# A change to a kernel

A Trainium2 kernel in raw Bass. Each change is traced through the code before it is run; then its result is given, and at the end why.

## The inputs

From the reference program:

~~~python
kernel_name = 'mk_adj_resnorm_d2_adj_r2_55b89d'
~~~

The reference program's inputs, by name, type and shape:

~~~text
x: float32 [8, 1024, 384]
adj: float32 [8, 1024, 1024]
L0_gnn_wq: float32 [384, 384]
L0_gnn_bq: float32 [384]
L0_gnn_wk: float32 [384, 384]
L0_gnn_bk: float32 [384]
L0_gnn_wv: float32 [384, 384]
L0_gnn_bv: float32 [384]
L0_gnn_wo: float32 [384, 384]
L0_gnn_bo: float32 [384]
L0_gnn_w1: float32 [384, 1536]
L0_gnn_b1: float32 [1536]
L0_gnn_w2: float32 [1536, 384]
L0_gnn_b2: float32 [384]
L0_gnn_alpha1: float32 [384]
L0_gnn_gamma1: float32 [384]
L0_gnn_alpha2: float32 [384]
L0_gnn_gamma2: float32 [384]
L1_gnn_Wq: float32 [384, 384]
L1_gnn_bq: float32 [384]
L1_gnn_Wk: float32 [384, 384]
L1_gnn_bk: float32 [384]
L1_gnn_Wv: float32 [384, 384]
L1_gnn_bv: float32 [384]
L1_gnn_beta: float32 []
~~~

## The kernel

This version passes the check below. Parts that the changes do not touch are left out, as marked.

~~~python
from contextlib import ExitStack
import concourse.bass as bass
from concourse import mybir
F32 = mybir.dt.float32
F32R = mybir.dt.float32r
ALU = mybir.AluOpType
ACT = mybir.ActivationFunctionType
P = 128
B, N, D = 8, 1024, 384
FF = 1536
QT = N // P
KT = D // P
CH = 512
NC = N // CH
TPC = CH // P
FT = FF // P
HEADS = (8, 12)
HD = (D // HEADS[0], D // HEADS[1])
GROUP = (2, 4)
VCOL = (64, 32)
RMS_EPS, LN_EPS = 1e-6, 1e-5
MASKED = -9e15
BIG = 3.0e38
STEPS = [QT * h for h in HEADS]
STEP0 = [0, STEPS[0]]
NSTEP = sum(STEPS)
GROUPS = [STEPS[l] // GROUP[l] for l in (0, 1)]
GROUP0 = [0, GROUPS[0]]
NGROUP = sum(GROUPS)
QK = 2 * KT
UNITS = ([("x", k, 0) for k in range(KT)] + [("qk", u, 0) for u in range(2)] + [("v", t, 0) for t in range(2)]
         + [("x", k, 1) for k in range(KT)] + [("v", 2, 0)] + [("qk", u, 1) for u in range(2)]
         + [("qk", 2, 0), ("qk", 2, 1), ("v", TPC - 1, 0)] + [("qk", u, c) for u in range(3, QK) for c in range(NC)]
         + [("v", t, 1) for t in range(TPC, QT)])
PROJ = len(UNITS)
SPLIT = PROJ - QT
VLATE = PROJ - TPC
LATE = (4, 3)
PE_LATE = ({-3: (0, 1), -1: (2, 3)}, {-3: (1,), -2: (2, 3)})
DVE_LATE = ({-2: (0, 1), -1: (2,), 0: (3,)}, {-3: (1,), -2: (2, 3)})
NEXT = KT + 2
TR = 2 * NC * KT
HU = NC * FT
LAST = 4
HIDDEN_AHEAD = 3
YS = HU - LAST - 1
ROOTS = 4 * QT
AHEAD = 3
TS = AHEAD + 1
PTS = 8
AS = 2
ADJ_USES = QT // AS
NORM_STEPS = (6, 10, 14)
NORM_LAST = (7, 8, 9)
def done(kind, i, c):
    return UNITS.index((kind, i, c)) + 1
def splits_through(n):
    return sum(kind != "v" for kind, _, _ in UNITS[0:n + 1])
def bank_of(l, n):
    if n >= VLATE - 2 * l:
        return (7, 4, 5, 6, 4, 7)[n - VLATE + 2] if l == 1 else (6, 4, 5, 7)[n - VLATE]
    return ((7, 4, 5, 6, 0, 1, 2, 3) if l == 1 else (2, 3, 0, 1, 4, 5, 6, 7))[n % 8]
def last_in_bank(l, n, bank):
    return max((m for m in range(n) if bank_of(l, m) == bank), default=None)
def head_tile(h):
    return h // (P // HD[1])
EXTRA = HEADS[0] - 2
TAIL = 64 - HD[0]
def pair_col(is_k, part, pair):
    return ((2 * is_k + part) * HEADS[0] // 2 + pair) * N
def stack_col(is_k, h):
    return (is_k * HEADS[1] + h) * N
STACK_ROWS = (((0, 0), (1, 32)), ((0, 0), (1, 64)))
SHIFTED_TO = (64, 32)
HELPED = (5, 12)
COPIES = ([(u, 1, (0, 1)) for u in range(QK)],
          [(u, c, (part,)) for c in range(NC) for part in range(2) for u in range(2)]
          + [(u, 1, (part,)) for u in range(2, QK) for part in range(2)])
BIASES = 2 * 4 + 2 + 2
def halved(layer, m):
    return layer == 1 and m == 0
def stack_dmas(layer, m, is_k):
    moves = []
    for c in range(NC if halved(layer, m) else 1):
        if layer == 0:
            for half in range(2):
                for part in range(2):
                    moves.append((64 * half + HD[0], TAIL, part, pair_col(is_k, part, HEADS[0] // 2 - 1),
                                  64 * half + TAIL * m, c))
        else:
            for j in range(P // HD[1]):
                for part, row in STACK_ROWS[is_k]:
                    moves.append((j * HD[1], HD[1], part, stack_col(is_k, m * (P // HD[1]) + j), row, c))
    return [move + (int((i + 1) * HELPED[0] // HELPED[1] > i * HELPED[0] // HELPED[1]),) for i, move in enumerate(moves)]
def stack_sem(layer, m, is_k):
    return 2 if (layer, m, is_k) == (1, KT - 1, 1) else is_k
def staged(layer, m, s, queue):
    tiles = [(l, i) for l in range(layer + 1) for i in range(KT if l < layer else m + 1)]
    return 16 * sum(d[-1] == queue for l, i in tiles for w in range(2) if stack_sem(l, i, w) == s
                    for d in stack_dmas(l, i, w))
def gnn_kernel(nc, x, adj, wq0, bq0, wk0, bk0, wv0, bv0, wo, bo, w1, b1, w2, b2, al1, ga1, al2, ga2,
               wq1, bq1, wk1, bk1, wv1, bv1, beta, out):
    with ExitStack() as ctx:
        def sb(name, shape, dt=F32, at=ctx):
            return at.enter_context(nc.sbuf_tensor(name, shape, dt))
        def sem(name):
            return ctx.enter_context(nc.semaphore(name))
        def dram(name, shape):
            return nc.dram_tensor(name, shape, F32, kind="Internal").ap()
        d_qk = dram("split_qk", [2, KT, 2, P, 2 * KT * P])
        d_v = dram("split_v", [2, P, 2 * KT * D])
        d_o = dram("split_o", [P, 2 * KT * D])
        d_ff = dram("split_ff", [FT, P, 2 * 2 * KT * P])
        X = sb("X", [P, QT, D])
        O = sb("O", [P, QT, D])
        V = sb("V", [P, QT, D])
# ... lines 117 to 126 left out
        OT = sb("OT", [P, 2, P])
# ... lines 128 to 134 left out
        arena = sb("arena", [P, 24 * N], F32R)
# ... lines 136 to 138 left out
        wv = sb("wv", [P, 2, KT, D], F32R, proj)
# ... lines 140 to 142 left out
        PT = sb("PT", [P, PTS, QT, P], at=attn)
        T = sb("T", [P, TS, N], at=attn)
        sb("below_wqk", [P, P + P], at=attn)
        maskt = sb("maskt", [P, N], at=attn)
        A = sb("A", [P, AS, N], at=attn)
# ... lines 148 to 156 left out
        ps = ctx.enter_context(nc.psum_tensor("ps", [P, 8, CH], F32))
        def f32(ap):
            return ap.bitcast(F32)
# ... lines 160 to 174 left out
        x_in = [sem(f"x_in{t}") for t in range(QT)]
        wqk_in = [sem(f"wqk_in{i}") for i in range(4)]
        wv_in = sem("wv_in")
        proj_ready = sem("proj_ready")
        proj_hi = sem("proj_hi")
        proj_done = sem("proj_done")
        stacked = [[sem(f"stacked_{w}_{e}") for w in ("q", "k", "last")] for e in ("sync", "gpsimd")]
        shifted = [sem("shifted_q"), sem("shifted_k")]
        adj_in = [sem(f"adj_in{i}") for i in range(AS)]
        mask_step = sem("mask_step")
        mask_ready = sem("mask_ready")
        scores_ready = sem("scores_ready")
        sum_ready = sem("sum_ready")
# ... lines 188 to 227 left out
        def rows(w):
            return w.rearrange("(k p) n -> p k n", p=P)
        PIECES = []
# ... lines 231 to 241 left out
        PW = 2 * KT * D
        EARLY = 3
        LATER = [6, *range(7, len(PIECES)), 3, 4, 5]
        IN_START = 2
        def split_at():
            return arena[:, 16 * N + KT * D:16 * N + KT * D + PW]
        def third_unit(i):
            return arena[:, 20 * N + i * 2 * KT * P:20 * N + (i + 1) * 2 * KT * P]
        def raw_at(i):
            return raw[i] if i < EARLY else R0[:]
        def split_view(i, part):
            s = split_at()
            kind = PIECES[i][3]
            if kind == "cols":
                return s.rearrange("p (m h k c) -> p h k m c", m=KT, h=2, k=KT)[:, part]
            if kind == "rows":
                return s.rearrange("p (h k n) -> p h k n", h=2, k=KT)[:, part]
            return s.rearrange("p (f h n) -> p h f n", f=KT, h=2)[:, part]
        def raw_view(i):
            v = raw_at(i)
            if PIECES[i][3] == "cols":
                return v.rearrange("p (k m c) -> p k m c", k=KT, m=KT)
            return v.rearrange("p (k n) -> p k n", k=KT)
# ... lines 265 to 278 left out
        def piece_outs(i):
            return len(PIECES[i][2])
        EARLY_OUT = 16 * sum(piece_outs(i) for i in range(EARLY))
        def later_out_through(k):
            return 16 * sum(piece_outs(i) for i in LATER[0:k + 1])
        def stack(is_k, h):
            c = stack_col(is_k, h)
            return arena[0:96, c:c + N]
        def half_rows(is_k, part, h):
            r, c = 64 * (h % 2), pair_col(is_k, part, h // 2)
            return arena[r:r + HD[0], c:c + N]
        def v_cols(layer, h):
            return slice(h * HD[layer], (h + 1) * HD[layer])
        def last_of_group(layer, s):
            return s < STEPS[layer] and s % GROUP[layer] == GROUP[layer] - 1
        def wait_alone(eng, sem_, value):
            eng.wait_ge(sem_, value)
            eng.sem_inc(waits_passed, 1)
        def unit_weights(sp, l, u):
            sp.dma_start(f32(wqk[:, u % 4, :]), d_qk[l, u // 2, u % 2]).then_inc(wqk_in[u % 4], 16)
        def first_weights(sp, l, units):
            for u in units:
                if u < 2:
                    unit_weights(sp, l, u)
            sp.dma_start(f32(wv[:]).rearrange("p h k n -> p (h k n)"), d_v[l]).then_inc(wv_in, 16)
            for u in units:
                if u >= 2:
                    unit_weights(sp, l, u)
        def store_and_next(sp, b, t):
            sp.wait_ge(x_free, b * QT + t + 1)
            nb = (b + 1) % B
            sp.dma_start(X[:, t, :], x[nb, t * P:(t + 1) * P, :]).then_inc(x_in[t], 16)
            sp.wait_ge(out_ready, b * QT + t + 1)
            sp.dma_start(out[b, t * P:(t + 1) * P, :], O[:, t, :]).then_inc(out_done[t], 16)
        def copy_stacks(eng, b, l, u, chunk, parts, mine):
            m, is_k = u // 2, u % 2
            cols = slice(chunk * CH, (chunk + 1) * CH) if halved(l, m) else slice(0, N)
            n = done("qk", u, chunk)
            if parts == (0,):
                wait_alone(eng, proj_hi, b * 2 * SPLIT + l * SPLIT + splits_through(n - 1))
            else:
                wait_alone(eng, proj_done, b * 2 * PROJ + l * PROJ + n)
            for row, n, part, col, at, c, queue in stack_dmas(l, m, is_k):
                if queue == mine and part in parts and (c == chunk or not halved(l, m)):
                    eng.dma_start(f32(arena[at:at + n, col + cols.start:col + cols.stop]),
                                  f32(staging(l, u, part)[row:row + n, cols])
                                  ).then_inc(stacked[queue][stack_sem(l, m, is_k)], 16)
        def shift_unit(copy, u):
            is_k, at = u % 2, SHIFTED_TO[u % 2]
            for j in range(P // HD[1]):
                col = stack_col(is_k, u // 2 * (P // HD[1]) + j)
                mm = copy(arena[at:at + HD[1], col:col + N], f32(staging(1, u, 0)[j * HD[1]:(j + 1) * HD[1], :]))
            mm.then_inc(shifted[is_k], 1)
        def wait_stacks(eng, b, l, m, is_k):
            for s in (is_k,) if stack_sem(l, m, is_k) == is_k else (is_k, 2):
                for queue in range(2):
                    eng.wait_ge(stacked[queue][s], b * staged(1, KT - 1, s, queue) + staged(l, m, s, queue))
        def o_space(i):
            return O[:].rearrange("p t n -> p (t n)")[:, i * N:(i + 1) * N]
        def staging(l, u, part):
            if l != 1:
                return arena[:, pair_col(u % 2, part, u // 2):pair_col(u % 2, part, u // 2) + N]
            if u != QK - 1:
                return stg[:, u % 2, part, :]
            return o_space(2 * part).bitcast(F32R)
        def adj_rows(l, t):
            return o_space(1) if l == 1 and t == 0 else A[:, (t + 1 - l) % AS, :]
        def t_slot(l, s):
            if l == 0:
                return T0[:, s % TS, :]
            return PT[:, 2 + s, :, :].rearrange("p k q -> p (k q)") if s < 2 else T[:, s % TS, :]
        def pt_slot(i):
            return (i + PTS // 2) % PTS
        def acts_b(l, i):
            return i % 4 == 1 if l == 1 else i % 2 == 1
        def scores_at(l, i):
            ahead = ((3,), (3, 4), (), (3,))[i % 4] if l == 1 else (AHEAD,)
            return [i + a for a in ahead if i + a < STEPS[l]]
        def exps_at(l, i):
            ahead = ((2,), (2, 3), (), (2,))[i % 4] if l == 1 and i >= 0 else (2,)
            return [i + a for a in ahead if i + a < STEPS[l]]
        def products_at(l, i):
            g = (i - l) // GROUP[l] - 1
            return g if (i - l) % GROUP[l] == 0 and 0 <= g < GROUPS[l] else None
        def t_bank(i, part):
            return 4 + (2 * i + part) % 3
        def pt_half(l, i, part):
            dst, src = PT[:, pt_slot(i), :, :], ps[:, t_bank(i, part), :]
            if l == 0:
                return dst[:, :, part * 64:part * 64 + 64], src.rearrange("p (k q) -> p k q", k=QT)
            return dst[:, part * 4:part * 4 + 4, :], src.rearrange("p (k q) -> p k q", k=4)
        def evacs_b(l, i, by):
            return sum(acts_b(l, j) == by for j in range(i))
        def wait_evac_b(eng, b, l, i, by):
            count = sum(evacs_b(l_, STEPS[l_], by) for l_ in (0, 1))
            eng.wait_ge(pt_evacB[by], b * count + l * evacs_b(0, STEPS[0], by) + evacs_b(l, i, by))
        def copied_at(l, i):
            G = GROUP[l]
            return i // G - 1 if G < i < STEPS[l] + G and i % G == G - 1 else None
        def scaled_at(l, i):
            return copied_at(l, i - l)
        def rms(link, b, idx, t, gain):
            nc.vector.wait_ge(rms_ready, b * 2 * QT + idx + 1)
            link(nc.vector.scalar_tensor_tensor(out=O[:, t, :], in0=O[:, t, :], scalar=stat[:, t, 2:3], in1=gain,
                                                op0=ALU.mult, op1=ALU.mult))
        def row_stats(src, t):
            nc.vector.bn_stats(stat[:, t, 4:10], src).then_inc(stats_step, 1)
        def row_variance(b, idx, t):
            wait_alone(nc.vector, stats_step, b * 2 * QT + idx + 1)
            nc.vector.bn_aggr(stat[:, t, 10:12], stat[:, t, 4:10]).then_inc(var_ready, 1)
        def norms_at(i):
            tiles = [(t, NORM_LAST if t == QT - 1 else NORM_STEPS) for t in range(QT)]
            return [(t, part) for t, after in tiles for part in range(3) if i == (t + 1) * HEADS[1] - 1 + after[part]]
        def layer_norm(b, src, dst, idx, t):
            nc.vector.wait_ge(ln_ready, b * 2 * QT + idx + 1)
            return nc.vector.tensor_scalar(dst, src, stat[:, t, 10:11], stat[:, t, 12:13], ALU.subtract, ALU.mult)
        def inverse_root(pool, b, n, src, eps, dst):
            nc.gpsimd.tensor_tensor(src, src, eps, ALU.add).then_inc(root_step, 1)
            pool.wait_ge(root_step, b * ROOTS + n)
            return nc.gpsimd.tensor_tensor(dst, src, powc, ALU.pow)
        def lo_tr(dve, b, k):
            c, kt = k % (NC * KT) // KT, k % KT
            dve.wait_ge(tr_hi, b * TR + k + 1)
            dve.tensor_tensor(xT1[:, c, 1, kt, :], ps[:, tr_bank(k), :], f32(xT1[:, c, 0, kt, :]), ALU.subtract
                              ).then_inc(tr_lo, 1)
        def tail_sum(dve, b, t):
            dve.wait_ge(pre2_ready, b * QT + t + 1)
            dve.wait_ge(y_rows, b * QT + t + 1)
            dve.tensor_tensor(O[:, t, :], ps[:, t % TPC, 0:D], O[:, t, :], ALU.add).then_inc(res_ready, 1)
        def tail_norms(dve, b, link, t):
            rms(link, b, QT + t, t, al2_b)
            dve.wait_ge(pool_step, b * QT + t + 1)
            link(dve.tensor_tensor(O[:, t, :], O[:, t, :], X[:, t, :], ALU.add))
            row_stats(O[:, t, :], t)
            row_variance(b, t, t)
        def tail_end(dve, b, t):
            layer_norm(b, O[:, t, :], X[:, t, :], t, t).then_inc(x_ready, 1)
        def lo_unit(dve, b, l, n):
            kind, i, c = UNITS[n]
            src, sl = ps[:, bank_of(l, n), :], slice(c * CH, (c + 1) * CH)
            if kind == "v":
                dve.wait_ge(proj_ready, b * 2 * PROJ + l * PROJ + n + 1)
                dve.tensor_tensor(V[:, i, :], src[:, 0:D], bvb[:, l, :], ALU.add).then_inc(proj_done, 1)
                return
            splits = sum(kind_ != "v" for kind_, _, _ in UNITS[0:n + 1])
            dve.wait_ge(proj_hi, b * 2 * SPLIT + l * SPLIT + splits)
            if kind == "x":
                dve.tensor_tensor(xT[:, 1, i, sl], src, f32(xT[:, 0, i, sl]), ALU.subtract).then_inc(proj_done, 1)
            else:
                m, is_k = i // 2, i % 2
                if (l, i, c) == (1, QK - 1, 0):
                    dve.wait_ge(mask_ready, b * QT + 1)
                dve.scalar_tensor_tensor(
                    out=staging(l, i, 1)[:, sl], in0=src, scalar=bqk[:, l % 2, is_k, m:m + 1],
                    in1=f32(staging(l, i, 0)[:, sl]), op0=ALU.add, op1=ALU.subtract).then_inc(proj_done, 1)
        def feed_forward(b, link):
            dve = nc.vector
# ... lines 436 to 438 left out
            def x1(t):
                rms(link, b, t, t, al1_b)
                dve.tensor_tensor(O[:, t, :], O[:, t, :], ga1_b, ALU.add).then_inc(x1_ready, 1)
# ... lines 442 to 475 left out
        def tr_bank(k):
            if k < NC * KT:
                return k
            return (7, 0, 1)[k % KT] if k < NC * KT + KT else 7
        def ao_bank(t):
            return (6 + t) % 8
        def transposed_unit(pe, k):
            c, kt = k % (NC * KT) // KT, k % KT
            for j in range(TPC):
                mm = pe.transpose(ps[:, tr_bank(k), j * P:(j + 1) * P], O[:, c * TPC + j, kt * P:(kt + 1) * P], ident[:])
            mm.then_inc(tr_ready, 1)
        block = ctx.enter_context(nc.Block())
        @block.sync
        def _(sp):
# ... lines 490 to 493 left out
            for i in range(EARLY):
                sp.wait_ge(w_lo, i + 1)
                if i == 2:
                    sp.dma_start(d_v[0], f32(wv[:]).rearrange("p h k n -> p (h k n)")).then_inc(split_out, 16)
                else:
                    for m in range(KT):
                        src = wqk[:, 2 * m + i, :] if m < 2 else third_unit(i)
                        sp.dma_start(d_qk[0, m, i], f32(src)).then_inc(split_out, 16)
            with nc.Fori(0, B, engines=[sp.engine], hint_back_edge=True) as b:
                for l in (0, 1):
                    if l == 1:
                        wait_alone(sp, later_out, later_out_through(len(LATER) - 1))
                        sp.wait_ge(ao_ready, b * QT + QT)
                        first_weights(sp, l, range(4))
                        sp.wait_ge(x_ready, b * QT + QT)
                        sp.dma_start(adj_rows(l, 0), adj[b, 0:P, :]).then_inc(adj_in[0], 16)
                    for u, c, parts in COPIES[l]:
                        copy_stacks(sp, b, l, u, c, parts, 0)
                        if u + 4 < QK and c == 1 and 1 in parts:
                            if l == 0:
                                wait_alone(sp, split_out, EARLY_OUT)
                            sp.wait_ge(proj_ready, b * 2 * PROJ + l * PROJ + done("qk", u, 1))
                            unit_weights(sp, l, u + 4)
                        if u == 3 and 1 in parts:
                            sp.dma_start(adj_rows(l, l), adj[b, l * P:(l + 1) * P, :]).then_inc(adj_in[l], 16)
                    for t in range(1 + l, QT):
                        if t >= AS:
                            sp.wait_ge(sum_ready, b * NSTEP + STEP0[l] + (t - AS + 1) * HEADS[l])
                        sp.dma_start(adj_rows(l, t), adj[b, t * P:(t + 1) * P, :]).then_inc(adj_in[t % AS], 16)
                        if l == 1 and t >= 3:
                            store_and_next(sp, b, t - 3)
                    if l == 0:
                        wait_alone(sp, later_out, later_out_through(0))
                        sp.wait_ge(sum_ready, b * NSTEP + STEPS[0])
                        sp.dma_start(f32(wos[:]).rearrange("p h k n -> p (h k n)"), d_o).then_inc(wo_in, 16)
                        wait_alone(sp, later_out, later_out_through(len(LATER) - 1))
                        sp.wait_ge(scores_ready, b * NSTEP + STEPS[0])
                        for f in range(FT):
                            w = 2 * half
                            sp.dma_start(f32(arena[:, f * w:(f + 1) * w]), d_ff[f]).then_inc(ff_in[f], 16)
                    else:
                        store_and_next(sp, b, QT - 3)
                        wait_alone(sp, mask_ready, b * QT + QT)
                        wait_alone(sp, sum_ready, b * NSTEP + NSTEP - HEADS[1])
                        for u in range(2):
                            unit_weights(sp, 0, u)
# ... lines 540 to 546 left out
            for i in range(4):
                sp.wait_ge(wqk_in[i], 16 * (2 * B * (2 if i < 2 else 1) + 1))
            sp.wait_ge(wv_in, 16 * (2 * B + 1))
            for t in range(QT):
                sp.wait_ge(x_in[t], 16 * (B + 1))
        @block.gpsimd
        def _(pool):
            nc.gpsimd.memset(ident[:], 0.0).then_inc(ident_zero, 1)
            pool.wait_ge(ident_zero, 1)
            nc.gpsimd.affine_select(out=ident[:], in_=ident[:], compare_op=ALU.not_equal, fill=1.0, base=0,
# ... lines 557 to 577 left out
            def step(ins):
                steps[0] += 1
                ins.then_inc(later_step, 1)
                wait_alone(pool, later_step, steps[0])
            def fetch(k):
                pool.dma_start(R0[:].rearrange("p (k n) -> p k n", k=KT), PIECES[LATER[k]][0]).then_inc(later_in, 16)
# ... lines 584 to 605 left out
            pool.wait_ge(bias_in, 16 * BIASES)
            nc.gpsimd.tensor_tensor(ga2_b, ga2_b, bo_b, ALU.subtract).then_inc(pconst_ready, 1)
            pool.wait_ge(pconst_ready, 4)
            pool.wait_ge(split_out, EARLY_OUT)
            def one_pass(b, first):
                for u, c, parts in COPIES[0]:
                    copy_stacks(pool, b, 0, u, c, parts, 1)
                for t in range(QT):
                    nc.gpsimd.tensor_tensor(X[:, t, :], X[:, t, :], bo_b, ALU.add).then_inc(xbo_ready, 1)
                if first:
                    for k in range(IN_START, len(LATER)):
# ... lines 617 to 621 left out
                for t in range(QT):
                    nc.gpsimd.tensor_tensor(X[:, t, :], X[:, t, :], ga2_b, ALU.add).then_inc(pool_step, 1)
                for t in range(QT):
                    pool.wait_ge(tr_ready, b * TR + NC * KT + (t // TPC + 1) * KT)
                    nc.gpsimd.tensor_tensor(O[:, t, :], O[:, t, :], b2_b, ALU.add).then_inc(pre2_ready, 1)
                n = QT
                for c in range(NC):
# ... lines 629 to 633 left out
                        n += 1
                        pool.wait_ge(var_ready, b * 2 * QT + t + 1)
                        inverse_root(pool, b, n, stat[:, t, 11:12], epsl, stat[:, t, 12:13]).then_inc(ln_ready, 1)
                def mask(t):
                    rows_, m = adj_rows(1, t), maskt[:]
                    if t == 1:
                        pool.wait_ge(proj_ready, b * 2 * PROJ + PROJ + done("qk", QK - 1, 1))
                    pool.wait_ge(mask_ready, b * QT + t)
                    wait_alone(pool, adj_in[t % AS], b * 32 * ADJ_USES + 16 * (ADJ_USES + t // AS + 1))
                    nc.gpsimd.tensor_scalar(m, rows_, 0.0, MASKED, ALU.is_le, ALU.mult).then_inc(mask_step, 1)
                    wait_alone(pool, mask_step, b * 2 * (QT - 1) + 2 * t - 1)
                    nc.gpsimd.tensor_scalar(rows_, rows_, betac[:, 0:1], None, ALU.mult).then_inc(mask_step, 1)
                    pool.wait_ge(mask_step, b * 2 * (QT - 1) + 2 * t)
                    nc.gpsimd.tensor_tensor(rows_, rows_, m, ALU.add).then_inc(mask_ready, 1)
                for u, c, parts in COPIES[1]:
                    copy_stacks(pool, b, 1, u, c, parts, 1)
                for t in range(1, QT + 2):
                    if t < QT:
                        mask(t)
                    if t >= 2:
                        pool.wait_ge(norm_done, b * NGROUP + GROUP0[1] + (t - 1) * (HEADS[1] // GROUP[1]))
                        nc.gpsimd.tensor_tensor(O[:, t - 2, :], O[:, t - 2, :], X[:, t - 2, :], ALU.add).then_inc(x_free, 1)
                        pool.wait_ge(var_ready, b * 2 * QT + QT + t - 1)
                        inverse_root(pool, b, 3 * QT + t - 1, stat[:, t - 2, 11:12], epsl,
# ... lines 658 to 662 left out
        def _(act):
            scaled = 0
            for i in range(EARLY):
                act.wait_ge(raw_in[i], 16)
                if PIECES[i][1] is not None:
                    nc.scalar.mul(raw[i], raw[i], PIECES[i][1]).then_inc(w_scaled, 1)
                    scaled += 1
                    act.wait_ge(w_scaled, scaled)
                for dst, src in split_parts(i, 0):
                    mm = nc.scalar.copy(dst, src)
                mm.then_inc(w_hi, 1)
            act.wait_ge(bias_in, 16 * BIASES)
            for l in (0, 1):
                nc.scalar.mul(bqk[:, l, 0, :], bqk[:, l, 0, :], float(HD[l]) ** -0.5).then_inc(w_scaled, 1)
            act.wait_ge(w_scaled, scaled + 2)
            def hi_unit(b, l, n):
                kind, i, c = UNITS[n]
                if kind == "v":
                    return
                act.wait_ge(proj_ready, b * 2 * PROJ + l * PROJ + n + 1)
                src, sl = ps[:, bank_of(l, n), :], slice(c * CH, (c + 1) * CH)
                if kind == "x":
                    nc.scalar.copy(xT[:, 0, i, sl], src).then_inc(proj_hi, 1)
                else:
                    m, is_k = i // 2, i % 2
                    if l == 1 and c == 0 and 0 < i // 2 and i != QK - 1:
                        wait_stacks(act, b, l, m - 1, is_k)
                        act.wait_ge(shifted[is_k], b * KT + m)
                    nc.scalar.activation(staging(l, i, 0)[:, sl], src, ACT.Identity,
                                         bias=bqk[:, l % 2, is_k, m:m + 1]).then_inc(proj_hi, 1)
                    if l == 1 and c == 1 and not is_k:
                        act.wait_ge(proj_hi, b * 2 * SPLIT + l * SPLIT + splits_through(n))
                        shift_unit(nc.scalar.copy, i)
            for n in range(NEXT):
                hi_unit(0, 0, n)
            def hi_tr(b, k):
                act.wait_ge(tr_ready, b * TR + k + 1)
                nc.scalar.copy(xT1[:, k % (NC * KT) // KT, 0, k % KT, :], ps[:, tr_bank(k), :]).then_inc(tr_hi, 1)
            with nc.Fori(0, B, engines=[act.engine], hint_back_edge=True) as b:
                for l in (0, 1):
# ... lines 703 to 705 left out
                    for i in range(-2, n + GROUP[l] + 2):
                        g = copied_at(l, i)
                        if g is not None:
                            act.wait_ge(pv_ready, b * NGROUP + GROUP0[l] + g + 1)
                            if g >= 2:
                                act.wait_ge(ob_ready, b * NGROUP + GROUP0[l] + g - 1)
                            nc.scalar.copy(OT[:, g % 2, :], ps[:, 7, 0:P]).then_inc(ot_evac, 1)
                        if i == n:
# ... lines 714 to 720 left out
                        if 0 <= i < n:
                            act.wait_ge(pt_ready, b * 2 * NSTEP + 2 * (STEP0[l] + i) + 1)
                            if i >= PTS:
                                act.wait_ge(pv_ready, b * NGROUP + GROUP0[l] + (i - PTS) // GROUP[l] + 1)
                            if l == 1 and i == PTS // 2:
                                for q in range(2):
                                    wait_stacks(act, b, l, KT - 1, q)
                            nc.scalar.copy(*pt_half(l, i, 0)).then_inc(pt_evacA, 1)
                            if acts_b(l, i):
                                act.wait_ge(pt_ready, b * 2 * NSTEP + 2 * (STEP0[l] + i) + 2)
                                nc.scalar.copy(*pt_half(l, i, 1)).then_inc(pt_evacB[1], 1)
                        for s in exps_at(l, i):
                            t, h = s // HEADS[l], s % HEADS[l]
                            act.wait_ge(sum_ready, b * NSTEP + STEP0[l] + s + 1)
                            nc.scalar.activation(t_slot(l, s), t_slot(l, s), ACT.Exp, bias=nmax[:, t, h:h + 1],
                                                 scale=-1.0, accum_out=rsum[:, t, h:h + 1]).then_inc(exp_ready, 1)
                    if l == 0:
                        def square(idx, t):
                            act.wait_ge(res_ready, b * 2 * QT + idx + 1)
                            if idx >= 1:
                                act.wait_ge(sq_ready, b * 2 * QT + idx)
                            nc.scalar.activation(sq, O[:, t, :], ACT.Square, scale=float(D) ** -0.5,
                                                 accum_out=stat[:, t, 0:1]).then_inc(sq_ready, 1)
# ... lines 744 to 750 left out
                        for k in range(HU):
# ... lines 752 to 754 left out
                            if k >= 2:
                                act.wait_ge(h_lo, b * HU + k - 1)
                            nc.scalar.activation(hs[:, k % 2, :], bank, ACT.Silu, bias=b1c[:, f:f + 1]).then_inc(silu_ready, 1)
                            if k >= LAST:
                                if k - LAST == FT - 1:
                                    act.wait_ge(y_rows, b * QT + TPC)
                                else:
                                    act.wait_ge(y_step, b * YS + k - LAST + 1 - (k - LAST >= FT))
                            nc.scalar.activation(hT[:, k % LAST, 0, :], bank, ACT.Silu, bias=b1c[:, f:f + 1]).then_inc(h_hi, 1)
                            if 2 <= k < 2 + KT:
# ... lines 765 to 772 left out
        def _(dve):
# ... lines 774 to 784 left out
            LINKS = QT * 3 + 1
            with nc.Fori(0, B, engines=[dve.engine], hint_back_edge=True) as b:
                chain = [0]
                def link(ins):
                    chain[0] += 1
                    ins.then_inc(dve_step, 1)
                    dve.wait_ge(dve_step, b * LINKS + chain[0])
                for l in (0, 1):
                    for n in range(KT if l else NEXT, PROJ - LATE[l]):
                        lo_unit(dve, b, l, n)
                        if l == 1 and UNITS[n][0] == "qk" and UNITS[n][2] == 1:
                            if UNITS[n][1] % 2:
                                dve.wait_ge(proj_hi, b * 2 * SPLIT + l * SPLIT + splits_through(n))
                                shift_unit(dve.tensor_copy, UNITS[n][1])
                        if l == 1 and n == PROJ - QT:
                            dve.wait_ge(adj_in[0], b * 32 * ADJ_USES + 16 * (ADJ_USES + 1))
                            link(dve.tensor_scalar(o_space(2), adj_rows(1, 0), 0.0, MASKED, ALU.is_le, ALU.mult))
                            dve.scalar_tensor_tensor(out=adj_rows(1, 0), in0=adj_rows(1, 0), scalar=betac[:, 0:1],
                                                     in1=o_space(2), op0=ALU.mult, op1=ALU.add).then_inc(mask_ready, 1)
                    n = STEPS[l]
                    G, hd, vc = GROUP[l], HD[l], VCOL[l]
                    for i in range(-AHEAD, n + 1 + max(G, NORM_LAST[-1])):
# ... lines 807 to 816 left out
                        for s in scores_at(l, i):
# ... lines 818 to 820 left out
                                    dve.wait_ge(mask_ready, b * QT + t + 1)
                                else:
                                    dve.wait_ge(adj_in[t % AS], b * 32 * ADJ_USES + 16 * (t // AS + 1))
                            if s >= TS:
                                dve.wait_ge(pt_ready, b * 2 * NSTEP + 2 * (STEP0[l] + s - TS) + 2)
                            if l == 1 and s == 0:
                                wait_stacks(dve, b, 1, 1, 1)
                            wait_alone(dve, scores_ready, b * NSTEP + STEP0[l] + s + 1)
                            nc.vector.tensor_tensor_reduce(
                                t_slot(l, s).rearrange("p (a n) -> p a n", a=2), ps[:, 2 * (s % 2):2 * (s % 2) + 2, :],
                                adj_rows(l, t).rearrange("p (a n) -> p a n", a=2), -1.0, BIG, ALU.add, ALU.min,
                                nmax[:, t, h:h + 1]).then_inc(sum_ready, 1)
                        for v in DVE_LATE[l].get(i, ()):
# ... lines 834 to 849 left out
                        if last >= 0 and last_of_group(l, last):
                            g = last // G
                            t, h0 = g * G // HEADS[l], g * G % HEADS[l]
                            dve.wait_ge(exp_ready, b * NSTEP + STEP0[l] + last + 1)
                            nc.vector.reciprocal(rsum[:, t, h0:h0 + G], rsum[:, t, h0:h0 + G]).then_inc(recip_ready, 1)
                        if l == 1 and i in (n + 3, n + 5):
# ... lines 856 to 869 left out
        def _(pe):
            pe.wait_ge(consts_ready, 1)
            def split_product(dst, a_hi, a_lo, b_hi, b_lo, first, last):
                pe.matmul(dst, a_hi, b_hi, start=first, stop=False)
                pe.matmul(dst, a_hi, b_lo, start=False, stop=False)
                return pe.matmul(dst, a_lo, b_hi, start=False, stop=last)
            def project(b, l, n):
                kind, i, c = UNITS[n]
                at = bank_of(l, n)
                bank = ps[:, at, :]
                before = last_in_bank(l, n, at)
                if before is not None:
                    pe.wait_ge(proj_done, b * 2 * PROJ + l * PROJ + before + 1)
                elif l == 1:
                    if 1 <= n <= 3:
                        pe.wait_ge(h_hi, b * HU + HU - 3 + n)
                    elif at < 4:
                        pe.wait_ge(res_ready, b * 2 * QT + QT + TPC + at + 1)
                if kind == "x":
                    for j in range(TPC):
                        t = c * TPC + j
                        if i == 0:
                            if l != 1:
                                pe.wait_ge(x_in[t], b * 16 + 16 + l // 2 * 16)
                            else:
                                pe.wait_ge(x_ready, b * QT + t + 1)
                        mm = pe.transpose(bank[:, j * P:(j + 1) * P], X[:, t, i * P:(i + 1) * P], ident[:])
                elif kind == "qk":
                    if c == 0:
                        per = (2 if i % 4 < 2 else 1)
                        pe.wait_ge(wqk_in[i % 4], b * 32 * per + l * 16 * per + 16 * (i // 4 + 1))
                    if i == 0:
                        pe.wait_ge(proj_done, b * 2 * PROJ + l * PROJ + done("x", KT - 1, c))
                    w = wqk[:, i % 4, :].rearrange("p (h k c) -> p h k c", h=2, k=KT)
                    sl = slice(c * CH, (c + 1) * CH)
                    for k in range(KT):
                        mm = split_product(bank, w[:, 0, k, :], w[:, 1, k, :], xT[:, 0, k, sl], xT[:, 1, k, sl],
                                           k == 0, k == KT - 1)
                else:
                    if i == 0:
                        pe.wait_ge(wv_in, b * 32 + l * 16 + 16)
                    sl = slice(i * P, (i + 1) * P)
                    for k in range(KT):
                        mm = split_product(bank[:, 0:D], xT[:, 0, k, sl], xT[:, 1, k, sl], wv[:, 0, k, :], wv[:, 1, k, :],
                                           k == 0, k == KT - 1)
                mm.then_inc(proj_ready, 1)
            def head_scores(b, s):
                t, h = s // HEADS[1], s % HEADS[1]
                if s >= 2:
                    pe.wait_ge(sum_ready, b * NSTEP + STEP0[1] + s - 1)
                if t == 0 and h * HD[1] % P == 0:
                    for q in range(2):
                        wait_stacks(pe, b, 1, head_tile(h), q)
                    for q in range(2):
                        pe.wait_ge(shifted[q], b * KT + head_tile(h) + 1)
                for c in range(NC):
                    sl = slice(c * CH, (c + 1) * CH)
# ... lines 927 to 929 left out
            def pair_scores(b, s, c):
                t, h = s // HEADS[0], s % HEADS[0]
                if c == 0:
                    if s >= 2:
                        pe.wait_ge(sum_ready, b * NSTEP + s)
                    if t == 0 and h < EXTRA:
                        pe.wait_ge(proj_done, b * 2 * PROJ + done("qk", h + 1, 1))
                    elif t == 0:
                        for q in range(2):
                            wait_stacks(pe, b, 0, KT - 1, q)
                sl = slice(c * CH, (c + 1) * CH)
                for p, (qp, kp) in enumerate(((0, 0), (1, 0), (0, 1))):
                    for j in range(2):
# ... lines 943 to 946 left out
            def turn_rows(b, g, j):
                at = slice(64 * j, 64 * j + 64)
                if j == 0:
                    wait_alone(pe, ot_evac, b * NGROUP + g + 1)
                else:
                    wait_alone(pe, ob_half, b * GROUPS[0] + g + 1)
                pe.transpose(ps[:, 7, at], OT[at, g % 2, :], ident[at, at]).then_inc((ob_half, ob_ready)[j], 1)
            def turn_step(b, i):
                for part in range(2):
                    if 2 * i + part < 3:
                        pe.wait_ge(proj_done, b * 2 * PROJ + 1 + last_in_bank(0, PROJ, t_bank(i, part)))
                if i >= 2:
                    wait_evac_b(pe, b, 0, i - 1, acts_b(0, i - 2))
# ... lines 960 to 1042 left out
                    def last_banks_read():
                        pe.wait_ge(norm_done, b * NGROUP + GROUP0[l] + GROUPS[l])
# ... lines 1045 to 1080 left out
                        def result(k, tiles):
                            c, f = k // FT, k % FT
                            w = arena[:, f * 2 * half + half:(f + 1) * 2 * half].rearrange("p (h n) -> p h n", h=2)
                            for j in tiles:
                                if c > 0 and f == 0:
                                    pe.wait_ge(res_ready, b * 2 * QT + QT + (c - 1) * TPC + j + 1)
                                sl = slice(j * P, (j + 1) * P)
                                mm = split_product(ps[:, j, 0:D], hT[:, k % LAST, 0, sl], hT[:, k % LAST, 1, sl],
                                                   w[:, 0, :], w[:, 1, :], f == 0, f == FT - 1)
                                if f == FT - 1:
                                    mm.then_inc(y_rows, 1)
                            return mm
# ... lines 1093 to 1115 left out
_INS = ['x', 'adj'] + ['L0_gnn_' + n for n in _L0] + ['L1_gnn_' + n for n in _L1]
def kernel(**inputs):
# ... lines 1118 to 1123 left out
    for name in _INS:
# ... lines 1125 to 1128 left out
        args.append(nc.dram_tensor(f"in_{name}", a.shape, _mybir.dt.from_np(a.dtype), kind="ExternalInput").ap())
    o = nc.dram_tensor("out_0", (B, N, D), _mybir.dt.float32, kind="ExternalOutput").ap()
# ... lines 1131 to 1134 left out
~~~

## The check

Each version is built for the chip and then run in the instruction-level simulator with its race detector on. The run must end, and the outputs must be finite and agree with the reference within bounds. A version can fail by a data race, a semaphore race, a deadlock, NaN or inf, wrong values, a read of memory that it has not written, or a refusal by the build. The simulator fills memory that was never written with NaN and refuses most reads of bytes that still belong to an earlier tile.

## Change 1, to the kernel above

~~~diff
--- before.py
+++ after.py
@@ -28,11 +28,16 @@
 GROUP0 = [0, GROUPS[0]]
 NGROUP = sum(GROUPS)
 QK = 2 * KT
-UNITS = ([("x", k, 0) for k in range(KT)] + [("qk", u, 0) for u in range(2)] + [("v", t, 0) for t in range(2)]
+FIRST_UNITS = [("x", k, 0) for k in range(KT)] + [("qk", u, 0) for u in range(2)]
+UNITS = (FIRST_UNITS + [("v", t, 0) for t in range(2)]
          + [("x", k, 1) for k in range(KT)] + [("v", 2, 0)] + [("qk", u, 1) for u in range(2)]
          + [("qk", 2, 0), ("qk", 2, 1), ("v", TPC - 1, 0)] + [("qk", u, c) for u in range(3, QK) for c in range(NC)]
+         + [("v", t, 1) for t in range(TPC, QT)],
+         FIRST_UNITS + [("x", k, 1) for k in range(KT)] + [("qk", u, 0) for u in (2, 3)]
+         + [("qk", u, 1) for u in (0, 1)] + [("v", 0, 0), ("qk", 2, 1), ("qk", 3, 1), ("v", 1, 0)]
+         + [("qk", 4, 0), ("qk", 4, 1), ("v", 2, 0), ("qk", 5, 0), ("v", 3, 0), ("qk", 5, 1)]
          + [("v", t, 1) for t in range(TPC, QT)])
-PROJ = len(UNITS)
+PROJ = len(UNITS[0])
 SPLIT = PROJ - QT
 VLATE = PROJ - TPC
 LATE = (4, 3)
@@ -52,10 +57,10 @@
 ADJ_USES = QT // AS
 NORM_STEPS = (6, 10, 14)
 NORM_LAST = (7, 8, 9)
-def done(kind, i, c):
-    return UNITS.index((kind, i, c)) + 1
-def splits_through(n):
-    return sum(kind != "v" for kind, _, _ in UNITS[0:n + 1])
+def done(l, kind, i, c):
+    return UNITS[l].index((kind, i, c)) + 1
+def splits_through(l, n):
+    return sum(kind != "v" for kind, _, _ in UNITS[l % 2][0:n + 1])
 def bank_of(l, n):
     if n >= VLATE - 2 * l:
         return (7, 4, 5, 6, 4, 7)[n - VLATE + 2] if l == 1 else (6, 4, 5, 7)[n - VLATE]
@@ -72,13 +77,13 @@
     return (is_k * HEADS[1] + h) * N
 STACK_ROWS = (((0, 0), (1, 32)), ((0, 0), (1, 64)))
 SHIFTED_TO = (64, 32)
-HELPED = (5, 12)
+HELPED = ((1, 4), (5, 12))
 COPIES = ([(u, 1, (0, 1)) for u in range(QK)],
-          [(u, c, (part,)) for c in range(NC) for part in range(2) for u in range(2)]
-          + [(u, 1, (part,)) for u in range(2, QK) for part in range(2)])
+          [(u, c, (part,)) for c in range(NC) for m in range(2) for part in range(2) for u in (2 * m, 2 * m + 1)]
+          + [(u, 1, (part,)) for u in range(4, QK) for part in range(2)])
 BIASES = 2 * 4 + 2 + 2
 def halved(layer, m):
-    return layer == 1 and m == 0
+    return layer == 1 and m <= 1
 def stack_dmas(layer, m, is_k):
     moves = []
     for c in range(NC if halved(layer, m) else 1):
@@ -91,7 +96,8 @@
             for j in range(P // HD[1]):
                 for part, row in STACK_ROWS[is_k]:
                     moves.append((j * HD[1], HD[1], part, stack_col(is_k, m * (P // HD[1]) + j), row, c))
-    return [move + (int((i + 1) * HELPED[0] // HELPED[1] > i * HELPED[0] // HELPED[1]),) for i, move in enumerate(moves)]
+    a, b = HELPED[not halved(layer, m)]
+    return [move + (int((i + 1) * a // b > i * a // b),) for i, move in enumerate(moves)]
 def stack_sem(layer, m, is_k):
     return 2 if (layer, m, is_k) == (1, KT - 1, 1) else is_k
 def staged(layer, m, s, queue):
@@ -313,9 +319,13 @@
         def copy_stacks(eng, b, l, u, chunk, parts, mine):
             m, is_k = u // 2, u % 2
             cols = slice(chunk * CH, (chunk + 1) * CH) if halved(l, m) else slice(0, N)
-            n = done("qk", u, chunk)
+            n = done(l, "qk", u, chunk)
+            if l == 1 and m == KT - 1 and parts == (0,):
+                for queue in range(2):
+                    wait_alone(eng, stacked[queue][is_k], b * staged(1, KT - 1, is_k, queue) + staged(1, 1, is_k, queue))
+                wait_alone(eng, shifted[is_k], b * KT + 2)
             if parts == (0,):
-                wait_alone(eng, proj_hi, b * 2 * SPLIT + l * SPLIT + splits_through(n - 1))
+                wait_alone(eng, proj_hi, b * 2 * SPLIT + l * SPLIT + splits_through(l, n - 1))
             else:
                 wait_alone(eng, proj_done, b * 2 * PROJ + l * PROJ + n)
             for row, n, part, col, at, c, queue in stack_dmas(l, m, is_k):
@@ -338,6 +348,9 @@
         def staging(l, u, part):
             if l != 1:
                 return arena[:, pair_col(u % 2, part, u // 2):pair_col(u % 2, part, u // 2) + N]
+            if u // 2 == 1:
+                c = stack_col(u % 2, HEADS[1] - 2 + part)
+                return arena[:, c:c + N]
             if u != QK - 1:
                 return stg[:, u % 2, part, :]
             return o_space(2 * part).bitcast(F32R)
@@ -414,13 +427,13 @@
         def tail_end(dve, b, t):
             layer_norm(b, O[:, t, :], X[:, t, :], t, t).then_inc(x_ready, 1)
         def lo_unit(dve, b, l, n):
-            kind, i, c = UNITS[n]
+            kind, i, c = UNITS[l % 2][n]
             src, sl = ps[:, bank_of(l, n), :], slice(c * CH, (c + 1) * CH)
             if kind == "v":
                 dve.wait_ge(proj_ready, b * 2 * PROJ + l * PROJ + n + 1)
                 dve.tensor_tensor(V[:, i, :], src[:, 0:D], bvb[:, l, :], ALU.add).then_inc(proj_done, 1)
                 return
-            splits = sum(kind_ != "v" for kind_, _, _ in UNITS[0:n + 1])
+            splits = splits_through(l, n)
             dve.wait_ge(proj_hi, b * 2 * SPLIT + l * SPLIT + splits)
             if kind == "x":
                 dve.tensor_tensor(xT[:, 1, i, sl], src, f32(xT[:, 0, i, sl]), ALU.subtract).then_inc(proj_done, 1)
@@ -504,7 +517,9 @@
                     if l == 1:
                         wait_alone(sp, later_out, later_out_through(len(LATER) - 1))
                         sp.wait_ge(ao_ready, b * QT + QT)
-                        first_weights(sp, l, range(4))
+                        for u in range(4):
+                            unit_weights(sp, l, u)
+                        sp.dma_start(f32(wv[:]).rearrange("p h k n -> p (h k n)"), d_v[l]).then_inc(wv_in, 16)
                         sp.wait_ge(x_ready, b * QT + QT)
                         sp.dma_start(adj_rows(l, 0), adj[b, 0:P, :]).then_inc(adj_in[0], 16)
                     for u, c, parts in COPIES[l]:
@@ -512,9 +527,9 @@
                         if u + 4 < QK and c == 1 and 1 in parts:
                             if l == 0:
                                 wait_alone(sp, split_out, EARLY_OUT)
-                            sp.wait_ge(proj_ready, b * 2 * PROJ + l * PROJ + done("qk", u, 1))
+                            sp.wait_ge(proj_ready, b * 2 * PROJ + l * PROJ + done(l, "qk", u, 1))
                             unit_weights(sp, l, u + 4)
-                        if u == 3 and 1 in parts:
+                        if u == 3 and c == NC - 1 and 1 in parts:
                             sp.dma_start(adj_rows(l, l), adj[b, l * P:(l + 1) * P, :]).then_inc(adj_in[l], 16)
                     for t in range(1 + l, QT):
                         if t >= AS:
@@ -637,7 +652,7 @@
                 def mask(t):
                     rows_, m = adj_rows(1, t), maskt[:]
                     if t == 1:
-                        pool.wait_ge(proj_ready, b * 2 * PROJ + PROJ + done("qk", QK - 1, 1))
+                        pool.wait_ge(proj_ready, b * 2 * PROJ + PROJ + done(1, "qk", QK - 1, 1))
                     pool.wait_ge(mask_ready, b * QT + t)
                     wait_alone(pool, adj_in[t % AS], b * 32 * ADJ_USES + 16 * (ADJ_USES + t // AS + 1))
                     nc.gpsimd.tensor_scalar(m, rows_, 0.0, MASKED, ALU.is_le, ALU.mult).then_inc(mask_step, 1)
@@ -676,7 +691,7 @@
                 nc.scalar.mul(bqk[:, l, 0, :], bqk[:, l, 0, :], float(HD[l]) ** -0.5).then_inc(w_scaled, 1)
             act.wait_ge(w_scaled, scaled + 2)
             def hi_unit(b, l, n):
-                kind, i, c = UNITS[n]
+                kind, i, c = UNITS[l % 2][n]
                 if kind == "v":
                     return
                 act.wait_ge(proj_ready, b * 2 * PROJ + l * PROJ + n + 1)
@@ -685,13 +700,16 @@
                     nc.scalar.copy(xT[:, 0, i, sl], src).then_inc(proj_hi, 1)
                 else:
                     m, is_k = i // 2, i % 2
-                    if l == 1 and c == 0 and 0 < i // 2 and i != QK - 1:
-                        wait_stacks(act, b, l, m - 1, is_k)
-                        act.wait_ge(shifted[is_k], b * KT + m)
+                    if l == 1 and c == 0 and i == QK - 2:
+                        wait_stacks(act, b, l, 0, is_k)
+                        act.wait_ge(shifted[is_k], b * KT + 1)
                     nc.scalar.activation(staging(l, i, 0)[:, sl], src, ACT.Identity,
                                          bias=bqk[:, l % 2, is_k, m:m + 1]).then_inc(proj_hi, 1)
                     if l == 1 and c == 1 and not is_k:
-                        act.wait_ge(proj_hi, b * 2 * SPLIT + l * SPLIT + splits_through(n))
+                        act.wait_ge(proj_hi, b * 2 * SPLIT + l * SPLIT + splits_through(l, n))
+                        if i == QK - 2:
+                            wait_stacks(act, b, l, 1, is_k)
+                            act.wait_ge(shifted[is_k], b * KT + 2)
                         shift_unit(nc.scalar.copy, i)
             for n in range(NEXT):
                 hi_unit(0, 0, n)
@@ -792,10 +810,13 @@
                 for l in (0, 1):
                     for n in range(KT if l else NEXT, PROJ - LATE[l]):
                         lo_unit(dve, b, l, n)
-                        if l == 1 and UNITS[n][0] == "qk" and UNITS[n][2] == 1:
-                            if UNITS[n][1] % 2:
-                                dve.wait_ge(proj_hi, b * 2 * SPLIT + l * SPLIT + splits_through(n))
-                                shift_unit(dve.tensor_copy, UNITS[n][1])
+                        if l == 1 and UNITS[1][n][0] == "qk" and UNITS[1][n][2] == 1:
+                            if UNITS[1][n][1] % 2:
+                                dve.wait_ge(proj_hi, b * 2 * SPLIT + l * SPLIT + splits_through(l, n))
+                                if UNITS[1][n][1] == QK - 1:
+                                    wait_stacks(dve, b, 1, 1, 1)
+                                    dve.wait_ge(shifted[1], b * KT + 2)
+                                shift_unit(dve.tensor_copy, UNITS[1][n][1])
                         if l == 1 and n == PROJ - QT:
                             dve.wait_ge(adj_in[0], b * 32 * ADJ_USES + 16 * (ADJ_USES + 1))
                             link(dve.tensor_scalar(o_space(2), adj_rows(1, 0), 0.0, MASKED, ALU.is_le, ALU.mult))
@@ -824,7 +845,7 @@
                             if s >= TS:
                                 dve.wait_ge(pt_ready, b * 2 * NSTEP + 2 * (STEP0[l] + s - TS) + 2)
                             if l == 1 and s == 0:
-                                wait_stacks(dve, b, 1, 1, 1)
+                                wait_stacks(dve, b, 1, 0, 1)
                             wait_alone(dve, scores_ready, b * NSTEP + STEP0[l] + s + 1)
                             nc.vector.tensor_tensor_reduce(
                                 t_slot(l, s).rearrange("p (a n) -> p a n", a=2), ps[:, 2 * (s % 2):2 * (s % 2) + 2, :],
@@ -874,7 +895,7 @@
                 pe.matmul(dst, a_hi, b_lo, start=False, stop=False)
                 return pe.matmul(dst, a_lo, b_hi, start=False, stop=last)
             def project(b, l, n):
-                kind, i, c = UNITS[n]
+                kind, i, c = UNITS[l % 2][n]
                 at = bank_of(l, n)
                 bank = ps[:, at, :]
                 before = last_in_bank(l, n, at)
@@ -899,7 +920,7 @@
                         per = (2 if i % 4 < 2 else 1)
                         pe.wait_ge(wqk_in[i % 4], b * 32 * per + l * 16 * per + 16 * (i // 4 + 1))
                     if i == 0:
-                        pe.wait_ge(proj_done, b * 2 * PROJ + l * PROJ + done("x", KT - 1, c))
+                        pe.wait_ge(proj_done, b * 2 * PROJ + l * PROJ + done(l % 2, "x", KT - 1, c))
                     w = wqk[:, i % 4, :].rearrange("p (h k c) -> p h k c", h=2, k=KT)
                     sl = slice(c * CH, (c + 1) * CH)
                     for k in range(KT):
@@ -933,7 +954,7 @@
                     if s >= 2:
                         pe.wait_ge(sum_ready, b * NSTEP + s)
                     if t == 0 and h < EXTRA:
-                        pe.wait_ge(proj_done, b * 2 * PROJ + done("qk", h + 1, 1))
+                        pe.wait_ge(proj_done, b * 2 * PROJ + done(0, "qk", h + 1, 1))
                     elif t == 0:
                         for q in range(2):
                             wait_stacks(pe, b, 0, KT - 1, q)
~~~

### Trace

1. Hunks in order.
 - `UNITS` becomes a pair of lists, one per layer, sharing `FIRST_UNITS`. `done` and `splits_through` take a layer.
 - `HELPED` becomes (1,4) for halved tiles and (5,12) for the rest. `COPIES[1]` alternates m=0 and m=1 within each chunk. `halved` covers m=0 and m=1 of layer 1.
 - `copy_stacks` gains waits on `stacked` and `shifted` before the m=2 copies.
 - `staging` puts u=2,3 into arena columns of heads 10 and 11.
 - `lo_unit`, `hi_unit`, `project`, `mask` and `pair_scores` take the new indices.
 - The sync queue loads `wqk` 0..3 before `wv`, and the adj load is guarded by `c == NC - 1`.
 - ACT's wait moves to `i == QK - 2`, on m=0. ACT and DVE gain m=1 waits before the u=4 and u=5 shifts. DVE's wait at s=0 becomes m=0.

2. Unit counts. Layer 1 is: 0-2 x c0; 3,4 qk0,qk1 c0; 5-7 x c1; 8,9 qk2,qk3 c0; 10,11 qk0,qk1 c1; 12 v0; 13 qk2 c1; 14 qk3 c1; 15 v1; 16,17 qk4; 18 v2; 19 qk5 c0; 20 v3; 21 qk5 c1; 22-25 v4..v7. That is 26 units, 18 of them splits, so PROJ=26 and SPLIT=18 hold for both layers. Where l is 2 (the next batch's first units), `l % 2` picks list 0 in `hi_unit`, `lo_unit`, `project` and `splits_through`. The late units 23-25 are still v5..v7.

3. Banks. `bank_of(1, n)` goes by index: n=8..15 use 7,4,5,6,0,1,2,3, n=16..19 use 7,4,5,6, n=20..25 use 7,4,5,6,4,7. `last_in_bank` supplies the wait for each reuse. Units 5-7 (now x c1) take banks 1-3, where `before` is None and the `res_ready` branch applies by bank. This closes.

4. Weights. Slot 0 is reloaded with u=4 after `done(1, "qk", 0, 1)` = 11, and slot 1 with u=5 after 12. Unit 10 and unit 11 are the last readers. PE needs u=4 at n=16; every unit the sync queue waits on before that load is one up to n=11, so no cycle arises. `mask` at t=1 waits for 22, which is qk5 c1, as before.

5. The adj load for t=1 now follows the copy (3, 1, (1,)), whose wait is `proj_done` 15. If A overlays the `wqk` slots of u=2,3 (allocation partly left out), units 13 and 14 are their last readers and both lie within 15.

6. New staging of u=2,3: q uses columns 10N..12N, k uses 22N..24N, all partitions. Could feed-forward weights in the arena still be read? Unit 8 follows units 5-7 on PE, whose `x_ready` waits for t=4..7 come after the last feed-forward tail. Matmuls complete in order, so the weights are finished with. First writer is `hi_unit` n=8 (part 0), then `lo_unit` (part 1), both ahead of the copies through `proj_hi` and `proj_done`.

7. Release of that staging. Writers of heads 8..11 are the m=2 copies and shifts. The copies wait for `staged(1, 1, ...)` on both queues and `shifted` at b*KT+2. The u=4 shift and u=5 shift wait for the same. For m=1 the threshold is the whole of m=0 and m=1, so every DMA sharing the semaphore up to there must have landed. `stack_sem` gives (1,2,1) its own semaphore; m=2 q copies are behind the wait on each queue, though the two queues pass it separately: each waits for the full m=1 counts of both queues, so nothing later can be needed to meet it. Closed.

8. Do the thresholds for m=0 still mean m=0? Facts:
 - `stack_sem(1, 0, 0)` and `stack_sem(1, 1, 0)` are both 0, so m=0 and m=1 of q share `stacked[queue][0]`.
 - One halved tile has 4 heads × 2 parts × 2 chunks = 16 moves. With (1,4), i=3,7,11,15 go to gpsimd: 4 there, 12 on sync; per chunk 2 and 6.
 - `staged(1, 0, 0, queue)` adds 16·12 for sync and 16·4 for gpsimd to layer 0's total.
 - `COPIES[1]` issues m=0 c=0, then m=1 c=0, then m=0 c=1, then m=1 c=1.
 Past layer 0's count, the sync increments arrive as 6 (m0 c0), 6 (m1 c0), 6 (m0 c1), 6 (m1 c1). The threshold of 12 is reached by m0 c0 plus m1 c0. On gpsimd, 2 + 2 = 4 likewise. So the wait for "m=0" passes with none of m=0's second chunk moved.

9. Before the change, m=1's staging was written only after `wait_stacks(act, b, l, m - 1, is_k)`, so no m=1 increment could arrive until m=0's count was complete. That line is removed and m=1 now has separate staging, so the increments of two tiles are in flight on one semaphore.

10. Who relies on it? ACT at `i == QK - 2`, c=0 (n=16): `wait_stacks(act, b, l, 0, is_k)`. It then writes `staging(1, 4, 0)`, which is `stg[0]`, columns 0..511, and at n=17 columns 512..1023 with no further stacked wait before the activation. The DMAs of u=0 chunk 1 read `stg[0]` columns 512..1023. Does another edge order them? PE's n=16 needs the u=4 weight DMA, issued on sync after those copies, but issue order on one queue is not completion order; the Trainium skill says a DMA's completion is known only from its own full semaphore count. The gpsimd share has not even that. The `proj_hi` and `proj_done` waits of n=10 only allow the copies to start. The m=1 wait in `hi_unit` sits after the n=17 activation. So the overwrite is unordered.

11. The same short threshold guards PE's `wait_stacks(pe, b, 1, head_tile(h), q)` for head 0, which reads chunk 1 of the stacks; DVE's new `wait_stacks(dve, b, 1, 0, 1)` has it too, but comes after DVE's m=1 wait before the u=5 shift. `head_scores` is partly left out, but the wait lines are printed. For k, semaphore 1 is shared by m=0 and m=1 in the same way.

12. How is it met? The wait at n=16 is the first thing wrong: m=1 c=0 and m=0 c=1 increments both count toward one threshold, nothing orders gpsimd's share of them against that wait, and several DMAs on a queue may land in any order. The Trainium skill warns of exactly two DMAs in flight sharing one semaphore, where the later one's completions fill the earlier one's count. The data race on `stg[0]` at n=17 follows from it.

13. Weighing: steps 2 to 7 close. Step 8 is certain from the counts alone, in the first batch. The forecast is a semaphore race on `stacked`, with the data race on the staging as the next likely name for the same fault; by wall time the values themselves might well be right.

Verdict before the run: it fails with a semaphore race (chance of passing: 7 in 100).

### Result

The version failed with a semaphore race.

~~~text
SemaphoreRace: Activation (I-14205) waits for semaphore $135 stacked_q_gpsimd >= 112, which can be met by Pool (I-952) (incremented it to 64), Pool (I-953) (incremented it to 80), Pool (I-964) (incremented it to 96), Pool (I-965) (incremented it to 112) and also by Pool (I-976) (incremented it to 128), Pool (I-977) (incremented it to 144), Pool (I-988) (incremented it to 160), Pool (I-989) (incremented it to 176): on hardware the wait may pass after either.
~~~

## Trying a fix

Steps 8 to 10 found this fault. The Activation wait `stacked_q_gpsimd >= 112` is layer 0's 48 plus 64 for `m=0`; Pool reaches 112 with `m=0` chunk 0 and `m=1` chunk 0, while its later increments reach 176. Clamping inside `wait_stacks` raises every early wait, PE and DVE included, to the complete count.

~~~diff
--- before.py
+++ after.py
@@ -341,4 +341,6 @@
             mm.then_inc(shifted[is_k], 1)
         def wait_stacks(eng, b, l, m, is_k):
+            if halved(l, m):
+                m = 1
             for s in (is_k,) if stack_sem(l, m, is_k) == is_k else (is_k, 2):
                 for queue in range(2):
~~~

The early waits now require 176 on the gpsimd q semaphore in batch 0. Increments of `m=2` q copies follow both queues' complete counts, so they cannot fill it. The new deadlock risk looks small: the last `m=1` copies need `proj_done` 15, before unit 16. Separate staging and the interleaved copies stay. The main doubt is another race, hidden so far, where the arena staging meets left-out allocations. Chance of passing: 80 in 100.

The patched version passed the check.

The run confirms that counting both halved tiles removes the reported race without a deadlock; the patched version was not run on a chip. It cures the fault but orders more than needed: ACT's u=4 write and PE's first wait now also need the `m=1` copies, so the change's separate wait on `m=0` is given up. `stack_sem` could instead give `m=1` its own semaphores. No run tested the k side alone.

## Why change 1 failed

An increment that a wait does not count is safe when ordered after the wait or after the increments that it counts. The deleted `wait_stacks(act, b, l, m - 1, is_k)` gave that order. The page measured stale data on trn2, so a chip is exposed too: `stg` can be overwritten while m=0 is still being copied (this kernel: not run on one).

The trace in hindsight. Steps 8 and 9 decided it.

Step 10 is false where it extends the ACT overwrite of "`stg[0]`" to gpsimd ("The gpsimd share has not even that"): `staging(1, 4, 0)` is only `stg[:, 0, 0, :]`. Gpsimd's moves are i=3,7,11,15, all part 1, which DVE's `lo_unit` overwrites. ACT's write meets only sync's part 0 copies. For these, step 10 also passes over what the `u=4` weight DMA orders: within one ring a later packet's write comes after an earlier packet's read. Where that DMA's packets cover the rings of the copies, PE's wait for it at n=16 puts the copies' reads before ACT's overwrite. Nothing of the kind orders gpsimd's part 1 reads against DVE's overwrite, so the exposure of `stg` stands there.

The message settles the short threshold on gpsimd; the sync one and the data race are not named. The patched version removes the short threshold on both queues, and with it the unordered overwrite. Step 5 made its point conditional on an overlay, and step 11 touches `head_scores`; both rest on partly left-out code.

To carry over. When a change lets a second tile's DMAs start before the first tile's are waited for, recount every wait on a semaphore they share: if later DMAs can fill the count, give each tile in flight its own semaphore, let the wait count all the tiles in flight, or order the later increments after the wait or after the increments that it counts.
